# A change to a kernel

A Trainium2 kernel in raw Bass. Each change is traced through the code before it is run; then its result is given, and at the end why.

## The inputs

The reference program's inputs, by name, type and shape:

~~~text
x: float32 [2, 1024, 256]
cond_1024: float32 [2, 256]
L0_cond_router_w: float32 [8, 256]
L0_cond_router_t_w: float32 [8, 256]
L0_cond_router_bias: float32 [8]
L0_cond_sw1: float32 [512, 256]
L0_cond_sw3: float32 [512, 256]
L0_cond_sw2: float32 [256, 512]
L0_cond_rw1: float32 [8, 128, 256]
L0_cond_rw2: float32 [8, 256, 128]
L0_attn_inproj_f: float32 [256, 1024]
L0_attn_conv_w_f: float32 [512, 4]
L0_attn_conv_b_f: float32 [512]
L0_attn_xproj_f: float32 [512, 48]
L0_attn_dt_w_f: float32 [16, 512]
L0_attn_dt_b_f: float32 [512]
L0_attn_Alog_f: float32 [512, 16]
L0_attn_Dp_f: float32 [512]
L0_attn_outproj_f: float32 [512, 256]
L0_attn_inproj_b: float32 [256, 1024]
L0_attn_conv_w_b: float32 [512, 4]
L0_attn_conv_b_b: float32 [512]
L0_attn_xproj_b: float32 [512, 48]
L0_attn_dt_w_b: float32 [16, 512]
L0_attn_dt_b_b: float32 [512]
L0_attn_Alog_b: float32 [512, 16]
L0_attn_Dp_b: float32 [512]
L0_attn_outproj_b: float32 [512, 256]
L0_attn_gate_w: float32 [512, 256]
L0_attn_gate_b: float32 [256]
L0_attn_proj_w: float32 [256, 256]
L0_attn_proj_b: float32 [256]
L0_ffn_phi: float32 [256, 64, 32]
L0_ffn_W: float32 [64, 256, 256]
L0_ffn_b: float32 [64, 256]
~~~

## The kernel

This version passes the check below. Parts that the changes do not touch are left out, as marked.

~~~python
import itertools
from contextlib import ExitStack
import numpy as np
import concourse.bass as bass
from concourse import mybir
F32 = mybir.dt.float32
F32R = mybir.dt.float32r
ALU = mybir.AluOpType
ACT = mybir.ActivationFunctionType
AX_X = mybir.AxisListType.X
P = 128
BATCH, SEQ, DM = 2, 1024, 256
TOKENS = BATCH * SEQ
CT = 512
KC = DM // P
SHARED, EXPERTS, EXPERT_H, TOP_K = 512, 8, 128, 2
SU = SHARED // P
UNITS = SU + EXPERTS
def split_products(nc, out, lhs, rhs, first, last):
    for i, (x, y) in enumerate(((0, 0), (0, 1), (1, 0))):
        mm = nc.tensor.matmul(out, lhs[x], rhs[y], start=first and i == 0, stop=last and i == 2)
    return mm
def wait(eng, semaphore, value):
    if isinstance(value, int) and value <= 0:
        return
    eng.wait_ge(semaphore, value)
def moe_phase(nc, a, cond, ahead):
    with ExitStack() as ctx:
        def sb(name, shape, dtype=F32):
            return ctx.enter_context(nc.sbuf_tensor("moe_" + name, shape, dtype))
        def ps(name, shape):
            return ctx.enter_context(nc.psum_tensor("moe_" + name, shape, F32))
        def sem(name):
            return ctx.enter_context(nc.semaphore("moe_" + name))
# ... lines 35 to 63 left out
        bias = sb("bias", [P, EXPERTS])
# ... lines 65 to 94 left out
        pieces = [flat.rearrange("p (d t c) -> p d t c", d=DC // KC, t=TAPS)
# ... lines 96 to 100 left out
        def _(sp):
            def load_raw(d):
                wait(sp, fold_done, len(pieces) * d)
                sp.dma_start(raw[:], a["inwu"][d]).then_inc(raw_in, 16)
                sp.dma_start(rw1[:].rearrange("p k c -> p (k c)"), a["convw"][d].partition_broadcast(P)).then_inc(raw_in, 16)
            def store_folded(d):
                sp.wait_ge(fold_done, len(pieces) * (d + 1))
                for i, piece in enumerate(pieces):
                    half, c = divmod(i, KC)
                    sp.dma_start(ahead.fold[d][:, half * DC // 2:(half + 1) * DC // 2, c], piece).then_inc(ahead.folded, 16)
            for dst, src in ((temb, a["temb_T"]), (rout_t, a["router_t_T"]), (rout, a["router_T"])):
                sp.dma_start(dst[:], src).then_inc(loaded_router, 16)
            for c in range(NC):
                sp.dma_start(xT[:, :, c * CT:(c + 1) * CT], a["xT"][:, :, c * CT:(c + 1) * CT]).then_inc(loaded_x[c], 16)
            sp.dma_start(bias[:], a["router_bias"].partition_broadcast(P)).then_inc(loaded_tri, 16)
            for dst, src in ((tri, a["tri"]), (ident, a["ident"])):
                sp.dma_start(dst[:], src).then_inc(loaded_tri, 16)
            for i, (dst, src) in enumerate(((sw1, a["sw1T"]), (sw3, a["sw3T"]), (sw2, a["sw2T"]), (rw1, a["rw1T"]),
                                            (rw2, a["rw2T"]))):
# ... lines 120 to 125 stand in the diff
                b, h = divmod(c, CB)
                if c == 2:
# ... lines 128 to 136 stand in the diff
                                 ).then_inc(stored[0][cc], 16)
                    sp.wait_ge(turned_back, KC * c + cc + 1)
                    sp.dma_start(cond[2 * b + 1, :, cc, (CB - 1 - h) * CT:(CB - h) * CT], rev_sb[:, cc, :]
                                 ).then_inc(stored[1][cc], 16)
                if c < 2:
                    store_folded(c)
                if c == 0:
                    load_raw(1)
            for slot in stored[0] + stored[1]:
                sp.wait_ge(slot, 16 * NC)
        @block.tensor
        def _(pe):
            pe.wait_ge(loaded_router, 3 * 16)
            pe.wait_ge(wide_made, 1)
            for b in range(BATCH):
                for k in range(KC):
                    mm = nc.tensor.matmul(t_part[:, b, :], temb_wide[:, k, b, :], rout_t[:, k, :],
                                          start=(k == 0), stop=(k == KC - 1))
            mm.then_inc(t_done, 1)
            for t in range(NT):
                if t % (CT // P) == 0:
                    pe.wait_ge(loaded_x[t * P // CT], 16)
                for k in range(KC):
                    mm = nc.tensor.matmul(logits[:, t, :], xT[:, k, t * P:(t + 1) * P], rout[:, k, :],
                                          start=(k == 0), stop=(k == KC - 1))
            mm.then_inc(logits_done, 1)
            pe.wait_ge(ident_done, 1)
            def chunk(c, first_chunk=False):
                xs = [[x_s[i][:, k, bass.ds(c * CT, CT)] for i in range(2)] for k in range(KC)]
                def hidden(u):
# ... lines 167 to 176 left out
                    for k in range(KC):
                        mm = split_products(nc, value, [w[:, k, u * P:(u + 1) * P] for w in w1_s], xs[k], k == 0, k == KC - 1)
                    mm.then_inc(first_done, 1)
                    if u < SU:
                        for k in range(KC):
                            mm = split_products(nc, factor, [w[:, k, u * P:(u + 1) * P] for w in w3_s], xs[k],
                                                k == 0, k == KC - 1)
                    else:
                        for t in range(CT // P):
                            for i in range(2):
                                gates = comb_s[i][:, t, u - SU:u - SU + 1].to_broadcast([P, P])
                                mm = nc.tensor.matmul(factor[:, t * P:(t + 1) * P], gates, ident_s[:],
                                                      start=(i == 0), stop=(i == 1))
                    mm.then_inc(first_done, 1)
                def project(u):
# ... lines 192 to 194 left out
                    for cc in range(KC):
                        if u == 0:
                            wait(pe, second_read, KC * c)
                        mm = split_products(nc, second[:, cc, :], [w[:, u, cc * P:(cc + 1) * P] for w in w2_s],
                                            [h[:, u % HB, :] for h in hid_s], u == 0, u == UNITS - 1)
                        if u == UNITS - 1:
                            mm.then_inc(second_done, 1)
                        elif cc == KC - 1:
                            mm.then_inc(hid_used, 1)
# ... lines 204 to 213 left out
        def _(act):
            def high(s):
# ... lines 216 to 221 left out
                nc.scalar.activation(part(s, 0), SPLITS[s][0], ACT.Copy).then_inc(high_done, 1)
# ... lines 223 to 225 left out
            nc.scalar.activation(ident_s[:], ident[:], ACT.Copy).then_inc(ident_done, 1)
            act.wait_ge(summed, 1)
            nc.scalar.activation(prob[:], score[:], ACT.Sigmoid).then_inc(probs_done, 1)
            def high_hidden(c, u):
# ... lines 230 to 232 left out
                else:
                    wait(act, second_done, KC * c)
                nc.scalar.activation(hid_s[0][:, u % HB, :], hid[:, u % 2, :], ACT.Copy).then_inc(hid_high, 1)
            def chunk(c, first_chunk=False):
                for u in range(UNITS):
                    act.wait_ge(first_done, 2 * (UNITS * c + u) + 1)
                    act.wait_ge(hid_done, UNITS * c + u + 2)
                    nc.scalar.activation(act_h[:, u % 2, :], first[:, u % 3, 0, :],
                                         ACT.Silu if u < SU else ACT.Gelu).then_inc(act_done, 1)
# ... lines 242 to 246 left out
                for cc in range(KC):
# ... lines 248 to 250 left out
                    nc.scalar.activation(out_sb[:, cc, :], second[:, cc, :], ACT.Copy,
                                         scale=1.0 / (1 + TOP_K)).then_inc(second_read, 1)
# ... lines 253 to 271 left out
        def _(dve):
# ... lines 273 to 309 left out
            def chunk(c):
                wait(dve, first_done, 2 * UNITS * c)
# ... lines 312 to 320 left out
                for u in range(UNITS):
                    dve.wait_ge(first_done, 2 * (UNITS * c + u) + 2)
                    dve.wait_ge(act_done, UNITS * c + u + 1)
                    wait(dve, hid_split, UNITS * c + u - 1)
                    nc.vector.tensor_tensor(hid[:, u % 2, :], act_h[:, u % 2, :], first[:, u % 3, 1, :],
                                            ALU.mult).then_inc(hid_done, 1)
# ... lines 327 to 329 left out
                for cc in range(KC):
                    dve.wait_ge(second_read, KC * c + cc + 1)
                    wait(dve, stored[1][cc], 16 * c)
# ... lines 333 to 336 left out
DIN, NST, DTR, TAPS = 512, 16, 16, 4
DC = DIN // P
GROUPS = 2 * BATCH
HALVES = SEQ // CT
D32 = 32
NG, NJ, NI = P // D32, NST * D32 // P, P // D32
# ... lines 343 to 345 left out
REPS = 5
# ... lines 347 to 349 left out
IWR = 2
# ... lines 351 to 361 left out
def pe_chores(k, p, r):
    n = k + 1
    more, done = n < GROUPS, k > 0
# ... lines 365 to 395 left out
class GateLoads:
    def __init__(self, nc, ctx):
        self.weights = ctx.enter_context(nc.sbuf_tensor("gate_weights", [P, 2 * KC, DM], F32))
        self.bias = ctx.enter_context(nc.sbuf_tensor("gate_bias", [P, KC], F32))
        self.loaded = ctx.enter_context(nc.semaphore("gate_loaded"))
    def load(self, sp, a):
        for dst, name in ((self.weights, "gatew"), (self.bias, "gateb")):
            sp.dma_start(dst[:], a[name]).then_inc(self.loaded, 16)
class FirstLoads:
    def __init__(self, nc, ctx, fold):
        def sb(name, shape):
            return ctx.enter_context(nc.sbuf_tensor("scan_" + name, shape, F32))
        self.fold = fold
        self.inwz = sb("inwz", [P, KC, DIN])
        self.inwf = sb("inwf", [P, IWR, KC, TAPS, P])
        self.xw = sb("xw", [P, 2, DC, XROWS])
        self.dtw = sb("dtw", [DTR + 1, 2, DIN])
# ... lines 413 to 427 stand in the diff
    def load_tokens(self, sp, cond, k):
        sp.dma_start(self.xin[k % 2][:, :, TAPS - 1:], cond[k]).then_inc(self.xin_in[k % 2], 16)
def mamba_phase(nc, a, cond, bc_rows, dd_rows, y_all, ahead):
    with ExitStack() as ctx:
        def sb(name, shape):
            return ctx.enter_context(nc.sbuf_tensor("scan_" + name, shape, F32))
        def ps(name, shape):
# ... lines 435 to 442 stand in the diff
        ident, sel = sb("ident", [P, P]), sb("sel", [P, D32])
        diag = sb("diag", [P, 2, DC, P])
        half_cb = sb("half_cb", [P, 2, DC])
        uc = sb("uc", [P, 2, DC, SEQ])
        sz = sb("sz", [P, SEQ])
        dbl = sb("dbl", [XROWS, SEQ])
        dd = sb("dd", [P, 2, SEQ])
        rep = sb("rep", [P, REPS, 2, SEQ])
        bc = sb("bc", [P, NJ, 2, SEQ])
# ... lines 452 to 457 stand in the diff
        vecs, inwz_in, inwf_in, xin_in = ahead.vecs, ahead.inwz_in, ahead.inwf_in, ahead.xin_in
        consts_in, outw_in, zeroed, halved, neg_done, diag_done = (sem(n) for n in (
            "consts_in", "outw_in", "zeroed", "halved", "neg_done", "diag_done"))
# ... lines 461 to 466 stand in the diff
        rep_in = [sem(f"rep_in{i}") for i in range(REPS)]
        da_done, scan_done, dbu_done = sem("da_done"), sem("scan_done"), sem("dbu_done")
        hc_done, pool_hc_done = sem("hc_done"), sem("pool_hc_done")
        ysum_done, yg_done, yo_stored = sem("ysum_done"), sem("yg_done"), sem("yo_stored")
        USES = bank_uses()
        def ready(eng, *key):
            bank, use = USES[key]
            eng.wait_ge(bank_ready[bank], use)
            return pb[:, bank, :], bank_free[bank]
# ... lines 476 to 481 stand in the diff
        block = ctx.enter_context(nc.Block())
        @block.sync
        def _(sp):
            def store_rows(k):
                freed(sp, *(("x", k, h) for h in range(HALVES)))
                sp.dma_start(bc_rows[k], dbl[BC_LO:BC_LO + 2 * NST, :]).then_inc(bc_out, 16)
            def load_rows(k, j):
                sp.wait_ge(bc_out, 16 * (k + 1))
                if k > 0:
                    end = UPP * (DC * k - 1) + NI * (j + 1)
                    sp.wait_ge(dbu_done, end)
# ... lines 493 to 499 stand in the diff
                sp.dma_start(dd_rows[w % 2], dd[:]).then_inc(dd_out, 16)
            def load_rep(w, i):
                sp.wait_ge(dd_out, 16 * (w + 1))
                e = NI * w + i
                if e >= REPS:
                    old_w, old_i = divmod(e - REPS, NI)
                    last = UPP * old_w + NI * (NJ - 1) + old_i
                    sp.wait_ge(da_done, last + 1)
# ... lines 508 to 514 stand in the diff
                ahead.load_u_weights(sp, q)
            def store_out(k, h):
                freed(sp, *(("o", k, cc, h) for cc in range(KC)))
                sp.dma_start(y_all[k][:, :, h * CT:(h + 1) * CT], yo[:]).then_inc(yo_stored, 16)
            def z_used(k):
                for h in range(HALVES):
                    bank, use = USES["z", k, DC - 1, h]
# ... lines 522 to 539 stand in the diff
                    w = DC * k + p
                    if p == 0 and k > 0:
                        load_rows(k, NJ - 1)
                        store_out(k - 1, 0)
                    nxt = {1: DC * n + IWR, 2: DC * (n + 1)}.get(p, PERIODS)
                    if nxt < PERIODS:
                        load_u_weights(nxt)
                    if p == DC - 1 and n < GROUPS:
                        store_rows(n)
# ... lines 549 to 557 left out
                    if p == 0 and k > 0:
                        store_out(k - 1, 1)
                        sp.dma_start(outw[:], a["outw"][k % 2]).then_inc(outw_in, 16)
# ... lines 561 to 569 left out
                store_out(GROUPS - 1, h)
            sp.wait_ge(yo_stored, 16 * HALVES * GROUPS)
        @block.tensor
        def _(pe):
            def claim(key):
                bank, use = USES[key]
                wait(pe, bank_free[bank], use - 1)
                return pb[:, bank, :], bank_ready[bank]
            def in_proj(k, dc, h, part=None):
# ... lines 579 to 585 stand in the diff
                out = pb[:, bank, :]
                taps = range(TAPS) if part is None else range(TAPS // 2 * part, TAPS // 2 * (part + 1))
                for t in taps:
                    for c in range(KC):
                        mm = nc.tensor.matmul(out, inwf[:, q % IWR, c, t, :], xin[k % 2][:, c, h * CT + t:h * CT + t + CT],
# ... lines 591 to 599 stand in the diff
                mm.then_inc(done, 1)
            def step_size(k, dc, h):
                out, done = claim(("t", k, dc, h))
                freed(pe, *(("x", k, i) for i in range(HALVES)))
                nc.tensor.matmul(out, dtw[:, k % 2, dc * P:(dc + 1) * P], dbl[0:DTR + 1, h * CT:(h + 1) * CT],
                                 start=True, stop=True).then_inc(done, 1)
            def z_gate(k, dc, h):
                out, done = claim(("z", k, dc, h))
                pe.wait_ge(inwz_in, 16 * (k + 1))
                for c in range(KC):
                    mm = nc.tensor.matmul(out, inwz[:, c, dc * P:(dc + 1) * P],
                                          xin[k % 2][:, c, TAPS - 1 + h * CT:TAPS - 1 + (h + 1) * CT],
                                          start=(c == 0), stop=(c == KC - 1))
                mm.then_inc(done, 1)
            def out_proj(k, cc, h):
                out, done = claim(("o", k, cc, h))
                pe.wait_ge(yg_done, DC * (k + 1))
                pe.wait_ge(outw_in, 16 * (k + 1))
                for dc in range(DC):
                    mm = nc.tensor.matmul(out, outw[:, dc, cc * P:(cc + 1) * P], uc[:, k % 2, dc, h * CT:(h + 1) * CT],
                                          start=(dc == 0), stop=(dc == DC - 1))
                mm.then_inc(done, 1)
            def skip(k, dc):
                wait(pe, yg_done, DC * k + dc)
# ... lines 624 to 626 left out
            def add_states(s0):
# ... lines 628 to 630 left out
                        pe.wait_ge(pool_hc_done, by_pool(s + 1))
                    else:
                        pe.wait_ge(hc_done, by_dve(s + 1))
                last = s0 % UPP == UPP - NI
                for h in range(HALVES):
                    for i in range(NI):
                        mm = nc.tensor.matmul(ysum[i * D32:(i + 1) * D32, h, :], sel[:],
                                              hc[:, (s0 + i) % HCR, h * CT:(h + 1) * CT],
                                              start=False, stop=last, tile_position=(0, i * D32))
# ... lines 640 to 648 stand in the diff
                for p in range(DC):
                    for r in range(NJ):
                        for kind, *args in pe_chores(k, p, r):
                            does[kind](*args)
                        add_states(UPP * (DC * k + p) + NI * r)
            for kind, *args in BACK:
                does[kind](*args)
        @block.scalar
        def _(act):
            def conv(k, dc, h):
                x, _ = ready(act, "u", k, dc, h)
                if k >= 2 and dc == 0 and h == 0:
                    for hh in range(HALVES):
                        for cc in range(KC):
                            bank, use = USES["o", k - 2, cc, hh]
                            act.wait_ge(bank_ready[bank], use)
                own = uc[:, k % 2, dc, h * CT:(h + 1) * CT]
                n = HALVES * (DC * k + dc) + h
# ... lines 667 to 672 stand in the diff
                    wait(act, bc_out, 16 * k)
                    nc.scalar.activation(dbl[:, h * CT:(h + 1) * CT], x[0:XROWS, :], ACT.Identity, bias=one_row[:]
                                         ).then_inc(free, 1)
            def step_in(k, dc):
                w = DC * k + dc
                wait(act, dd_out, 16 * w)
                for h in range(HALVES):
                    x, free = ready(act, "t", k, dc, h)
                    nc.scalar.activation(dd[:, 0, h * CT:(h + 1) * CT], x, ACT.Abs).then_inc(soft, 1)
                    nc.scalar.activation(dd[:, 1, h * CT:(h + 1) * CT], x, ACT.Relu).then_inc(free, 1)
            def step_exp(w):
# ... lines 684 to 690 stand in the diff
                x, _ = ready(act, "z", k, dc, h)
                wait(act, yg_done, DC * k + dc)
                nc.scalar.activation(sz[:, h * CT:(h + 1) * CT], x, ACT.Tanh, scale=0.5).then_inc(thz_done, 1)
            def decay(s):
                w, r = divmod(s, UPP)
                i, e = r % NI, NI * w + r % NI
                if r < NI:
                    act.wait_ge(rep_in[e % REPS], 16 * (e // REPS + 1))
# ... lines 699 to 701 left out
                        act.wait_ge(scan_done, old + 1)
                    else:
                        act.wait_ge(hc_done, by_dve(old + 1))
                k, dc = divmod(w, DC)
                nc.scalar.activation(hs[:, s % HSR, :], rep[:, e % REPS, 0, :], ACT.Exp,
                                     scale=neg_a[:, k % 2, NI * dc + i, r // NI:r // NI + 1]).then_inc(da_done, 1)
            def out_rows(k, cc, h):
                n = HALVES * k + h
# ... lines 710 to 722 stand in the diff
            act.wait_ge(neg_done, 2)
            for w in range(PERIODS):
                k, p = divmod(w, DC)
                for r in range(UPP):
                    decay(UPP * w + r)
                    if w + 1 < PERIODS and r == STEP_IN_AT:
                        step_in(*divmod(w + 1, DC))
                    if r == TANH_Z_AT:
# ... lines 731 to 746 left out
        def _(pool):
            def inputs(s):
                w, r = divmod(s, UPP)
                j, e = r // NI, NI * w + r % NI
                if r < NI:
                    pool.wait_ge(rep_in[e % REPS], 16 * (e // REPS + 1))
                if w % DC == 0 and r % NI == 0:
                    pool.wait_ge(bc_in[j], 2 * 16 * (w // DC + 1))
                wait(pool, scan_done, s - DBR + 1)
                nc.gpsimd.tensor_tensor(dbu[:, s % DBR, :], rep[:, e % REPS, 1, :], bc[:, j, 0, :], ALU.mult
                                        ).then_inc(dbu_done, 1)
            def weigh(s):
# ... lines 759 to 783 stand in the diff
                    inputs(s)
# ... lines 785 to 793 stand in the diff
        @block.vector
        def _(dve):
            def conv(k, dc, h):
                n = HALVES * (DC * k + dc) + h
                dve.wait_ge(sig_done, n + 1)
                x, free = ready(dve, "u", k, dc, h)
                own = uc[:, k % 2, dc, h * CT:(h + 1) * CT]
                nc.vector.scalar_tensor_tensor(own, x, vec[:, k % 2, 0, dc:dc + 1], own, ALU.add, ALU.mult
                                               ).then_inc(free, 1)
            def gate_in(k, dc, h):
                dve.wait_ge(thz_done, HALVES * (DC * k + dc) + h + 1)
                x, free = ready(dve, "z", k, dc, h)
                own = sz[:, h * CT:(h + 1) * CT]
                nc.vector.scalar_tensor_tensor(own, own, 1.0, x, ALU.add, ALU.mult).then_inc(free, 1)
            def gate_out(w):
# ... lines 809 to 812 left out
            def scan(s):
                dve.wait_ge(da_done, s + 1)
                dve.wait_ge(dbu_done, s + 1)
                if pool_unit(s):
                    wait(dve, ysum_done, s - HCR + 1)
# ... lines 818 to 820 left out
            def weigh(s):
                w, r = divmod(s, UPP)
                dve.wait_ge(scan_done, s + 1)
                if w % DC == 0:
                    dve.wait_ge(bc_in[r // NI], 2 * 16 * (w // DC + 1))
                wait(dve, ysum_done, s - HCR + 1)
                nc.vector.tensor_tensor(hc[:, s % HCR, :], hs[:, s % HSR, :], bc[:, r // NI, 1, :], ALU.mult
                                        ).then_inc(hc_done, 1)
# ... lines 829 to 837 stand in the diff
                    scan(UPP * w + r)
                    if w > 0 and r == GATE_OUT_AT:
                        gate_out(w - 1)
                    if r == GATE_IN_AT:
                        for h in range(HALVES):
                            gate_in(k, p, h)
                    if (p, r) in CONV_AT and k + 1 < GROUPS:
                        conv(k + 1, *CONV_AT[p, r])
                    if not pool_unit(UPP * w + r):
                        weigh(UPP * w + r)
            gate_out(PERIODS - 1)
def mamba_inputs(i):
    g = {k[8:]: np.asarray(v) for k, v in i.items() if k.startswith("L0_attn_")}
    def both(f):
        return np.stack([f(g, "_f"), f(g, "_b")])
    def by_partition(v):
        return v.reshape(2, DC, P).transpose(2, 0, 1)
    def x_weights(w):
# ... lines 856 to 862 stand in the diff
        "convw": both(lambda g, d: g["conv_w" + d].reshape(DC, P, TAPS).transpose(0, 2, 1).reshape(-1)),
        "xw": both(lambda g, d: x_weights(g["xproj" + d])).transpose(1, 0, 2, 3),
# ... lines 865 to 871 stand in the diff
NCH = NP // CT
MT = SEQ // P
JT = CT // P
XPT = P // SLOTS
FAR = 1.0e30
def mix_phase(nc, a, y_all, x1_rows, x1_stored, kept, gates):
    xt_s, xm_s = kept["xt_s"], kept["xm_s"]
    with ExitStack() as ctx:
        def sb(name, shape):
            return ctx.enter_context(nc.sbuf_tensor("mix_" + name, shape, F32))
        def ps(name, shape):
            return ctx.enter_context(nc.psum_tensor("mix_" + name, shape, F32))
        def sem(name):
            return ctx.enter_context(nc.semaphore("mix_" + name))
# ... lines 886 to 916 left out
        def piece_low(engine, eng, u):
            b, cc = divmod(u, KC)
            eng.wait_ge(xt_high, u + 1)
            engine.tensor_tensor(xt_s[1][:, cc, b, :], xm_t[:, cc, b, :], xt_s[0][:, cc, b, :].bitcast(F32), ALU.subtract
                                 ).then_inc(xt_low, 1)
        def mix(engine, eng, c):
            for k in range(KC):
                eng.wait_ge(gate_done, KC * c + k + 1)
                eng.wait_ge(dif_done, KC * c + k + 1)
                engine.tensor_tensor(dif[:, c, k, :], dif[:, c, k, :], gate[:, c % 2, k, :], ALU.mult
                                        ).then_inc(mul_done, 1)
            for k in range(KC):
                eng.wait_ge(mul_done, KC * c + k + 1)
                if c >= 2:
                    eng.wait_ge(proj_mm, KC * (c - 1))
                engine.tensor_tensor(y[:, c % 2, k, :], dif[:, c, k, :], backward(yb, k, c), ALU.add
                                        ).then_inc(y_done, 1)
        TG = MT // 2
        block = ctx.enter_context(nc.Block())
        @block.sync
        def _(sp):
            for c in range(NC):
# ... lines 939 to 944 left out
                if c == 0:
                    gates.load(sp, a)
                    for dst, name in ((pw, "projw"), (prb, "projb"), (rv, "temb_T"), (kept["ident"], "ident")):
                        sp.dma_start(dst[:], a[name]).then_inc(loaded_c, 16)
# ... lines 949 to 960 left out
        def _(pe):
            def gate_sums(c):
# ... lines 963 to 965 left out
                for cc in range(KC):
                    for k in range(2 * KC):
                        rhs = yf[:, k, c * CT:(c + 1) * CT] if k < KC else backward(yb, k - KC, c)
                        mm = nc.tensor.matmul(pg[:, c % 2, cc, :], gw[:, k, cc * P:(cc + 1) * P], rhs,
                                              start=(k == 0), stop=(k == 2 * KC - 1))
                    mm.then_inc(gate_mm, 1)
            def project(c):
                pe.wait_ge(y_done, KC * (c + 1))
                for cc in range(KC):
                    if c >= 1:
                        pe.wait_ge(res_done, KC * (c - 1) + cc + 1)
                    for k in range(KC):
                        mm = nc.tensor.matmul(pp[:, cc, :], pw[:, k, cc * P:(cc + 1) * P], y[:, c % 2, k, :],
                                              start=(k == 0), stop=(k == KC - 1))
                    mm.then_inc(proj_mm, 1)
            def turn(g):
                b, kind, j = g // (2 * TG), g // TG % 2, g % TG
# ... lines 983 to 988 left out
                for q in range(4):
                    cc, m = q % 2, 2 * j + q // 2
                    src = x1[:, cc, b * SEQ:(b + 1) * SEQ] if kind == 0 else xm_t[:, cc, b, :]
                    mm = nc.tensor.transpose(tr[:, g % 2, q * P:(q + 1) * P], src[:, m * P:(m + 1) * P], kept["ident"][:])
# ... lines 993 to 1008 left out
        def _(act):
# ... lines 1010 to 1027 left out
            def turned_out(g):
                b, kind, j = g // (2 * TG), g // TG % 2, g % TG
# ... lines 1030 to 1172 left out
def ffn_phase(nc, a, x1_rows, kept, out):
    xt_s, xm_s, half_sum, phi, phi_s, ident = (kept[n] for n in ("xt_s", "xm_s", "half_sum", "phi", "phi_s", "ident"))
    loaded_phi, phi_split = kept["loaded_phi"], kept["phi_split"]
    with ExitStack() as ctx:
        def sb(name, shape, dtype=F32):
            return ctx.enter_context(nc.sbuf_tensor("ffn_" + name, shape, dtype))
        def ps(name, shape):
            return ctx.enter_context(nc.psum_tensor("ffn_" + name, shape, F32))
        def sem(name):
            return ctx.enter_context(nc.semaphore("ffn_" + name))
# ... lines 1183 to 1251 left out
        def _(pe):
# ... lines 1253 to 1274 left out
            def gather(c, m, b):
# ... lines 1276 to 1279 left out
                for cc in range(KC):
                    mm = split_products(nc, sl[:, b, cc, :], [x[:, b, m, cc * P:(cc + 1) * P] for x in xm_s],
                                        [w[:, m % 2, :] for w in tanh_s], m == 0, m == MT - 1)
                mm.then_inc(slots_step, 1)
            def turn(c, m, b, first):
                pe.wait_ge(exp_done, 2 * (MT * c + m) + b + 1)
                bank = oy if first and b == 1 else tb
# ... lines 1287 to 1294 left out
                for j in range(JT):
                    mm = nc.tensor.transpose(bank[:, j * P:(j + 1) * P], ex[:, m % 2, b, j * P:(j + 1) * P], ident[:])
# ... lines 1297 to 1301 left out
            def experts(c, j, first):
# ... lines 1303 to 1313 left out
                bank = oy if j % 2 == 0 else tb
                for b in range(BATCH):
                    for k in range(KC):
                        for n in range(XPT):
                            mm = nc.tensor.matmul(bank[n * SLOTS:(n + 1) * SLOTS, b * DM:(b + 1) * DM],
# ... lines 1319 to 1338 left out
        def _(act):
# ... lines 1340 to 1344 left out
            def chunk(c, final=False):
                for m in range(MT):
# ... lines 1347 to 1358 left out
                    for b in range(BATCH):
                        nc.scalar.activation(ex[:, m % 2, b, :], lsb[:, m % 2, b, :], ACT.Exp,
                                             bias=nmax[:, bass.ds(c + 1, 1), m, b],
# ... lines 1362 to 1367 left out
                for cc in range(KC):
                    nc.scalar.activation(slots[:, 0, cc, :], sl[:, 0, cc, :], ACT.Identity, scale=-0.5,
                                         bias=half_sum[:, cc, 0:1]).then_inc(sl_act, 1)
                if not final:
                    act.wait_ge(loaded_phi, 16 * (c + 2))
                    act.wait_ge(l_done, BATCH * MT * (c + 1))
                    nc.scalar.activation(phi_s[0][:], phi[:], ACT.Copy).then_inc(phi_high, 1)
# ... lines 1375 to 1384 left out
        def _(dve):
# ... lines 1386 to 1390 left out
            def turn_out(c, m, first):
                dve.wait_ge(et_turned, 2 * (MT * c + m) + 2)
                wait(dve, out_done, MT * (c - 1) + m + 1)
                bank = oy if first else tb
                nc.vector.tensor_copy(et[:, 1, :, m * P:(m + 1) * P], bank[:].rearrange("p (j s) -> p j s", j=JT)
                                      ).then_inc(et_dve, 1)
            def add_output(c, m, last=False):
                dve.wait_ge(out_done, MT * c + m + 1)
                dve.wait_ge(alpha_done, MT * c + m + 1)
                bank = (oy, tb)[m % 2] if last else oy
# ... lines 1401 to 1404 left out
            def chunk(c, first=False, final=False):
                for m in range(MT):
# ... lines 1407 to 1416 left out
                    wait(dve, split_done, 2 * t)
# ... lines 1418 to 1422 left out
                    wait(dve, slots_step, 2 * (t - 1))
# ... lines 1424 to 1430 left out
                wait(dve, y_mm, JT * c)
# ... lines 1432 to 1442 left out
                for j in range(JT):
                    dve.wait_ge(y_mm, JT * c + j + 1)
                    bank = oy if j % 2 == 0 else tb
# ... lines 1446 to 1460 left out
            for m in range(MT):
# ... lines 1462 to 1464 left out
                for b in range(BATCH):
                    last = nc.vector.scalar_tensor_tensor(xres[:, m % 2, b, :], acc[:, m, b, :], rden[:, m, b:b + 1],
                                                          xres[:, m % 2, b, :], ALU.mult, ALU.add)
                last.then_inc(res_done, 1)
def ffn_inputs(i):
    g = {k: np.asarray(v) for k, v in i.items()}
    w = g["L0_ffn_W"].reshape(NP // P, XPT, KC, P, DM).transpose(0, 3, 1, 2, 4)
    b = g["L0_ffn_b"].reshape(NP // P, XPT, 1, DM)
    return {
        "phi": rows(g["L0_ffn_phi"].reshape(DM, NP)), "ew": np.ascontiguousarray(w),
        "ebias": np.broadcast_to(b, (NP // P, XPT, SLOTS, DM)).reshape(NP // P, P, DM).transpose(1, 0, 2),
# ... lines 1476 to 1482 stand in the diff
def rows(w, k=P):
    w = np.asarray(w)
    return np.ascontiguousarray(w.reshape(w.shape[0] // k, k, -1).transpose(1, 0, 2))
def moe_inputs(i):
    g = {k: np.asarray(v) for k, v in i.items()}
    return {
        "xT": rows(g["x"].reshape(TOKENS, DM).T), "temb_T": rows(g["cond_1024"].T),
        "router_T": rows(g["L0_cond_router_w"].T), "router_t_T": rows(g["L0_cond_router_t_w"].T),
# ... lines 1491 to 1495 left out
def mix_and_ffn(nc, a, y_all, x1_rows, out, gates):
    with ExitStack() as ctx:
        kept = {name: ctx.enter_context(nc.sbuf_tensor(name, shape, F32)) for name, shape in (
# ... lines 1499 to 1502 left out
        for name, shape in (("xt_s", [P, KC, BATCH, SEQ]), ("xm_s", [P, BATCH, MT, DM]), ("phi_s", [P, KC, CT])):
            kept[name] = [ctx.enter_context(nc.sbuf_tensor(f"{name}{i}", shape, F32R)) for i in range(2)]
        for name in ("loaded_phi", "phi_split"):
            kept[name] = ctx.enter_context(nc.semaphore(name))
# ... lines 1507 to 1509 left out
def build(nc, a, out):
    cond = nc.dram_tensor("cond", [GROUPS, P, KC, SEQ], F32).ap()
    bc_rows = nc.dram_tensor("bc_rows", [GROUPS, 2 * NST, SEQ], F32).ap()
    dd_rows = nc.dram_tensor("dd_rows", [2, P, 2, SEQ], F32).ap()
    fold = nc.dram_tensor("fold", [2, P, DC, KC, TAPS, P], F32).ap()
    y_all = nc.dram_tensor("y_all", [GROUPS, P, KC, SEQ], F32).ap()
    x1_rows = nc.dram_tensor("x1_rows", [P, BATCH, MT, DM], F32).ap()
    with ExitStack() as outer:
        with ExitStack() as ctx:
            ahead = FirstLoads(nc, ctx, fold)
# ... lines 1520 to 1534 left out
~~~

## The check

Each version is built for the chip and then run in the instruction-level simulator with its race detector on. The run must end, and the outputs must be finite and agree with the reference within bounds. A version can fail by a data race, a semaphore race, a deadlock, NaN or inf, wrong values, a read of memory that it has not written, or a refusal by the build. The simulator fills memory that was never written with NaN and refuses most reads of bytes that still belong to an earlier tile. The race detector takes semaphore waits and drains, with what follows from them, as order. Queue order serves between TensorE's matmuls and transposes, except in the row-tile case below; on another engine it does not order a compute instruction's write after an earlier compute instruction's read, whatever the distance. It also counts as data races, when nothing orders them, two engines on one PSUM bank and 32-partition quadrant, reads included; two matmuls from different row tiles of one tiling mode into one bank and quadrant; and two Pool instructions in which different Q7 cores both read or both write the same 16 partitions, the cores being counted from each operand's start partition. A wait on an engine's compute instruction covers its earlier compute instructions. Most reads of SBUF or PSUM bytes last written under another tensor's name are refused, padding included.

## Change 1, to the kernel above

~~~diff
--- before.py
+++ after.py
@@ -120,6 +120,7 @@
                 sp.dma_start(dst[:], src).then_inc(loaded_w[i], 16)
             ahead.load_vectors(sp, a)
             ahead.load_z_weights(sp, a, 0)
+            ahead.load_raw_weights(sp, a)
             sp.wait_ge(split_done, len(SPLITS))
             load_raw(0)
             for c in range(NC):
@@ -128,9 +129,6 @@
                     for cc in range(KC):
                         sp.wait_ge(stored[0][cc], 2 * 16)
                     ahead.load_tokens(sp, cond, 0)
-                    sp.wait_ge(ahead.folded, 2 * len(pieces) * 16)
-                    for q in range(IWR):
-                        ahead.load_u_weights(sp, q)
                 for cc in range(KC):
                     sp.wait_ge(second_read, KC * c + cc + 1)
                     sp.dma_start(cond[2 * b, :, cc, h * CT:(h + 1) * CT], out_sb[:, cc, :]
@@ -413,15 +411,19 @@
         self.vec = sb("vec", [P, 2, 2, DC])
         self.neg_a = sb("neg_a", [P, 2, DC * NI, NJ])
         self.one_row = sb("one_row", [XROWS, 1])
+        self.taps = sb("taps", [P, DC, TAPS])
         self.xin = [sb("xin0", [P, KC, TAPS - 1 + SEQ])]
         self.vecs, self.inwz_in, self.folded = (ctx.enter_context(nc.semaphore("scan_" + n)) for n in ("vecs", "inwz_in", "folded"))
         self.inwf_in = [ctx.enter_context(nc.semaphore(f"scan_inwf_in{i}")) for i in range(IWR)]
         self.xin_in = [ctx.enter_context(nc.semaphore(f"scan_xin_in{i}")) for i in range(2)]
     def load_vectors(self, sp, a):
-        for dst, name in ((self.vec, "vecs"), (self.neg_a, "alog"), (self.one_row, "one_row"), (self.xw, "xw"), (self.dtw, "dtw")):
+        for dst, name in ((self.vec, "vecs"), (self.neg_a, "alog"), (self.one_row, "one_row"), (self.xw, "xw"), (self.dtw, "dtw"),
+                          (self.taps, "taps")):
             sp.dma_start(dst[:], a[name]).then_inc(self.vecs, 16)
     def load_z_weights(self, sp, a, k):
         sp.dma_start(self.inwz[:], a["inwz"][k % 2]).then_inc(self.inwz_in, 16)
+    def load_raw_weights(self, sp, a):
+        sp.dma_start(self.inwf[:, 0].rearrange("p k d c -> p k (d c)"), a["inwu"][0]).then_inc(self.inwf_in[0], 16)
     def load_u_weights(self, sp, q):
         k, dc = divmod(q, DC)
         sp.dma_start(self.inwf[:, q % IWR], self.fold[k % 2][:, dc]).then_inc(self.inwf_in[q % IWR], 16)
@@ -435,8 +437,8 @@
             return ctx.enter_context(nc.psum_tensor("scan_" + name, shape, F32))
         def sem(name):
             return ctx.enter_context(nc.semaphore("scan_" + name))
-        inwz, inwf, xw, dtw, vec, neg_a, one_row = (ahead.inwz, ahead.inwf, ahead.xw, ahead.dtw, ahead.vec, ahead.neg_a,
-                                                    ahead.one_row)
+        inwz, inwf, xw, dtw, vec, neg_a, one_row, taps = (ahead.inwz, ahead.inwf, ahead.xw, ahead.dtw, ahead.vec, ahead.neg_a,
+                                                          ahead.one_row, ahead.taps)
         ahead.xin.append(sb("xin1", [P, KC, TAPS - 1 + SEQ]))
         xin = ahead.xin
         outw = sb("outw", [P, DC, DM])
@@ -452,6 +454,7 @@
         dbu = sb("dbu", [P, DBR, SEQ])
         hc = sb("hc", [P, HCR, SEQ])
         yo = sb("yo", [P, KC, CT])
+        u0 = hc[:].rearrange("p s t -> p (s t)")[:, 0:DC * (TAPS + SEQ)].rearrange("p (d t) -> p d t", d=DC)
         ysum = ps("ysum", [P, HALVES, CT])
         hs = ps("hs", [P, HSR, SEQ])
         pb = ps("pb", [P, 2, CT])
@@ -461,6 +464,7 @@
         bank_ready = [sem(f"bank_ready{i}") for i in range(2)]
         bank_free = [sem(f"bank_free{i}") for i in range(2)]
         th_done, sig_done, thz_done = sem("th_done"), sem("sig_done"), sem("thz_done")
+        u0_zeroed, u0_done, conv0, uc0_done = sem("u0_zeroed"), sem("u0_done"), sem("conv0"), sem("uc0_done")
         bc_out = sem("bc_out")
         bc_in = [sem(f"bc_in{j}") for j in range(NJ)]
         soft, delta_done, du_done, dd_out = sem("soft"), sem("delta_done"), sem("du_done"), sem("dd_out")
@@ -476,6 +480,22 @@
         def freed(eng, *keys):
             for bank in range(2):
                 wait(eng, bank_free[bank], max((USES[key][1] for key in keys if USES[key][0] == bank), default=0))
+        def u_weights_at(q):
+            return 16 * (q // IWR - q % IWR)
+        def wait_uc(eng, k, dcs):
+            if k == 0:
+                eng.wait_ge(uc0_done, dcs[-1] + 1)
+            else:
+                freed(eng, *(("u", k, dc, h) for dc in dcs for h in range(HALVES)))
+        def step_add(engine, eng, w):
+            eng.wait_ge(soft, (HALVES + 2) * (w + 1))
+            freed(eng, *(("t", *divmod(w, DC), h) for h in range(HALVES)))
+            engine.tensor_tensor(dd[:, 0, :], dd[:, 0, :], dd[:, 1, :], ALU.add).then_inc(delta_done, 1)
+        def step_du(engine, eng, w):
+            k, dc = divmod(w, DC)
+            eng.wait_ge(delta_done, w + 1)
+            wait_uc(eng, k, [dc])
+            engine.tensor_tensor(dd[:, 1, :], dd[:, 0, :], uc[:, k % 2, dc, :], ALU.mult).then_inc(du_done, 1)
         def wait_hc(eng, s):
             wait(eng, hc_done, by_dve(s))
             wait(eng, pool_hc_done, by_pool(s))
@@ -493,7 +513,7 @@
                     wait_hc(sp, end)
                 for i in range(2):
                     src = bc_rows[k][i * NST + NG * j:i * NST + NG * (j + 1), :]
-                    sp.dma_start(bc[:, j, i, :], src.unsqueeze(1).to_broadcast([NG, D32, SEQ])).then_inc(bc_in[j], 16)
+                    sp.dma_start(bc[:, j, i, :], src.unsqueeze(0).to_broadcast([D32, NG, SEQ])).then_inc(bc_in[j], 16)
             def store_step(w):
                 sp.wait_ge(delta_done, w + 1)
                 sp.wait_ge(du_done, w + 1)
@@ -508,7 +528,7 @@
                     sp.wait_ge(dbu_done, last + 1)
                 src = dd_rows[w % 2][i * D32:(i + 1) * D32].rearrange("d k t -> d (k t)")
                 sp.dma_start(rep[:, e % REPS].rearrange("p k t -> p (k t)"),
-                             src.unsqueeze(0).to_broadcast([NG, D32, 2 * SEQ])).then_inc(rep_in[e % REPS], 16)
+                             src.unsqueeze(1).to_broadcast([D32, NG, 2 * SEQ])).then_inc(rep_in[e % REPS], 16)
             def load_u_weights(q):
                 bank, use = USES["u", *divmod(q - IWR, DC), HALVES - 1]
                 sp.wait_ge(bank_ready[bank], use)
@@ -522,18 +542,19 @@
                     sp.wait_ge(bank_ready[bank], use)
             for dst, name in ((ident, "ident"), (sel, "sel")):
                 sp.dma_start(dst[:], a[name]).then_inc(consts_in, 16)
-            sp.dma_start(outw[:], a["outw"][0]).then_inc(outw_in, 16)
-            for q in range(IWR, DC):
-                load_u_weights(q)
-            ahead.load_tokens(sp, cond, 1)
-            for q in range(DC, DC + IWR):
-                load_u_weights(q)
             store_rows(0)
-            for j in range(NJ):
-                load_rows(0, j)
+            load_rows(0, 0)
             store_step(0)
             for i in range(NI):
                 load_rep(0, i)
+            for j in range(1, NJ):
+                load_rows(0, j)
+            sp.dma_start(outw[:], a["outw"][0]).then_inc(outw_in, 16)
+            ahead.load_tokens(sp, cond, 1)
+            bank, use = USES["u", 0, DC - 1, HALVES - 1]
+            sp.wait_ge(bank_ready[bank], use)
+            for q in range(DC, DC + IWR):
+                ahead.load_u_weights(sp, q)
             for k in range(GROUPS):
                 n = k + 1
                 for p in range(DC):
@@ -579,7 +600,7 @@
                 q = DC * k + dc
                 if part in (None, 0):
                     out, _ = claim(("u", k, dc, h))
-                    pe.wait_ge(inwf_in[q % IWR], 16 * (q // IWR + 1))
+                    pe.wait_ge(inwf_in[q % IWR], u_weights_at(q))
                     pe.wait_ge(xin_in[k % 2], 16 * (k // 2 + 1))
                     pe.wait_ge(zeroed, 2)
                 bank = USES["u", k, dc, h][0]
@@ -591,9 +612,15 @@
                                               start=(t == 0 and c == 0), stop=(t == TAPS - 1 and c == KC - 1))
                 if part in (None, 1):
                     mm.then_inc(bank_ready[bank], 1)
+            def first_in_proj(dc, h):
+                out, done = claim(("u", 0, dc, h))
+                for c in range(KC):
+                    mm = nc.tensor.matmul(out, inwf[:, 0, c, dc, :], xin[0][:, c, TAPS - 1 + h * CT:TAPS - 1 + (h + 1) * CT],
+                                          start=(c == 0), stop=(c == KC - 1))
+                mm.then_inc(done, 1)
             def x_proj(k, h):
                 out, done = claim(("x", k, h))
-                freed(pe, *(("u", k, dc, h) for dc in range(DC)))
+                wait_uc(pe, k, range(DC))
                 for dc in range(DC):
                     mm = nc.tensor.matmul(out[0:XROWS, :], xw[:, k % 2, dc, :], uc[:, k % 2, dc, h * CT:(h + 1) * CT],
                                           start=(dc == 0), stop=(dc == DC - 1))
@@ -640,9 +667,14 @@
                         if h == HALVES - 1:
                             mm.then_inc(ysum_done, 1)
             does = {"u": in_proj, "x": x_proj, "t": step_size, "z": z_gate, "o": out_proj, "skip": skip}
-            pe.wait_ge(vecs, 5 * 16)
+            pe.wait_ge(vecs, 6 * 16)
+            pe.wait_ge(inwf_in[0], 16)
+            pe.wait_ge(xin_in[0], 16)
             for kind, *args in FRONT:
-                does[kind](*args)
+                if kind == "u":
+                    first_in_proj(*args[1:])
+                else:
+                    does[kind](*args)
             pe.wait_ge(consts_in, 2 * 16)
             pe.wait_ge(diag_done, 2 * DC)
             for k in range(GROUPS):
@@ -667,6 +699,14 @@
                 nc.scalar.activation(own, x, ACT.Tanh, scale=0.5, bias=half_cb[:, k % 2, dc:dc + 1]).then_inc(th_done, 1)
                 act.wait_ge(th_done, n + 1)
                 nc.scalar.activation(own, own, ACT.Copy, scale=0.5, bias=0.5).then_inc(sig_done, 1)
+            def first_conv(dc, h):
+                x, free = ready(act, "u", 0, dc, h)
+                nc.scalar.activation(u0[:, dc, TAPS - 1 + h * CT:TAPS - 1 + (h + 1) * CT], x, ACT.Copy).then_inc(u0_done, 1)
+                nc.scalar.activation(uc[:, 0, dc, h * CT:(h + 1) * CT], x, ACT.Identity, scale=taps[:, dc, TAPS - 1:TAPS],
+                                     bias=vec[:, 0, 0, dc:dc + 1]).then_inc(free, 1)
+            def first_silu(dc):
+                act.wait_ge(conv0, (TAPS - 1) * (dc + 1))
+                nc.scalar.activation(uc[:, 0, dc, :], uc[:, 0, dc, :], ACT.Silu).then_inc(uc0_done, 1)
             def copy_rows(k):
                 for h in range(HALVES):
                     x, free = ready(act, "x", k, h)
@@ -684,7 +724,8 @@
                 act.wait_ge(soft, (HALVES + 2) * w + HALVES)
                 nc.scalar.activation(dd[:, 0, :], dd[:, 0, :], ACT.Exp, scale=-1.0).then_inc(soft, 1)
             def step_ln(w):
-                nc.scalar.preload_act_table_set("natural_log_exp_and_others")
+                if w > 0:
+                    nc.scalar.preload_act_table_set("natural_log_exp_and_others")
                 act.wait_ge(soft, (HALVES + 2) * w + HALVES + 1)
                 nc.scalar.activation(dd[:, 0, :], dd[:, 0, :], ACT.Ln, bias=1.0).then_inc(soft, 1)
             def gate_tanh(k, dc, h):
@@ -710,13 +751,17 @@
                 wait(act, yo_stored, 16 * n)
                 x, free = ready(act, "o", k, cc, h)
                 nc.scalar.activation(yo[:, cc, :], x, ACT.Copy, scale=0.5).then_inc(free, 1)
-            act.wait_ge(vecs, 5 * 16)
+            act.wait_ge(vecs, 6 * 16)
             nc.scalar.activation(neg_a[:], neg_a[:], ACT.Exp).then_inc(neg_done, 1)
             act.wait_ge(halved, 1)
             for dc in range(DC):
                 for h in range(HALVES):
-                    conv(0, dc, h)
+                    first_conv(dc, h)
+                if dc > 0:
+                    first_silu(dc - 1)
+            first_silu(DC - 1)
             copy_rows(0)
+            nc.scalar.preload_act_table_set("natural_log_exp_and_others")
             step_in(0, 0)
             step_exp(0)
             step_ln(0)
@@ -759,25 +804,14 @@
                 pool.wait_ge(scan_done, s + 1)
                 nc.gpsimd.tensor_tensor(hc[:, s % HCR, :], hc[:, s % HCR, :], bc[:, s % UPP // NI, 1, :], ALU.mult
                                         ).then_inc(pool_hc_done, 1)
-            def step_add(w):
-                pool.wait_ge(soft, (HALVES + 2) * (w + 1))
-                freed(pool, *(("t", *divmod(w, DC), h) for h in range(HALVES)))
-                nc.gpsimd.tensor_tensor(dd[:, 0, :], dd[:, 0, :], dd[:, 1, :], ALU.add).then_inc(delta_done, 1)
-            def step_du(w):
-                k, dc = divmod(w, DC)
-                pool.wait_ge(delta_done, w + 1)
-                freed(pool, *(("u", k, dc, h) for h in range(HALVES)))
-                nc.gpsimd.tensor_tensor(dd[:, 1, :], dd[:, 0, :], uc[:, k % 2, dc, :], ALU.mult).then_inc(du_done, 1)
             nc.gpsimd.memset(ahead.xin[0][:, :, 0:TAPS - 1], 0.0).then_inc(zeroed, 1)
             nc.gpsimd.memset(xin[1][:, :, 0:TAPS - 1], 0.0).then_inc(zeroed, 1)
             pool.wait_ge(consts_in, 2 * 16)
-            pool.wait_ge(vecs, 5 * 16)
+            pool.wait_ge(vecs, 6 * 16)
             for d in range(2):
                 for dc in range(DC):
                     nc.gpsimd.tensor_scalar(diag[:, d, dc, :], ident[:], vec[:, d, 1, dc:dc + 1], None, ALU.mult
                                             ).then_inc(diag_done, 1)
-            step_add(0)
-            step_du(0)
             for w in range(PERIODS):
                 for r in range(UPP):
                     s = UPP * w + r
@@ -785,9 +819,9 @@
                     if s >= POOL_LAG and pool_unit(s - POOL_LAG):
                         weigh(s - POOL_LAG)
                     if w + 1 < PERIODS and r == ADD_AT:
-                        step_add(w + 1)
+                        step_add(nc.gpsimd, pool, w + 1)
                     if w + 1 < PERIODS and r == DU_AT:
-                        step_du(w + 1)
+                        step_du(nc.gpsimd, pool, w + 1)
             for s in range(UNITS_ALL - POOL_LAG, UNITS_ALL):
                 if pool_unit(s):
                     weigh(s)
@@ -829,9 +863,17 @@
             nc.vector.tensor_scalar(half_cb[:], vec[:, :, 0, :], 0.5, None, ALU.mult).then_inc(halved, 1)
             dve.wait_ge(neg_done, 1)
             nc.vector.tensor_scalar(neg_a[:], neg_a[:], -1.0, None, ALU.mult).then_inc(neg_done, 1)
+            nc.vector.memset(u0[:, :, 0:TAPS - 1], 0.0).then_inc(u0_zeroed, 1)
+            dve.wait_ge(u0_zeroed, 1)
             for dc in range(DC):
-                for h in range(HALVES):
-                    conv(0, dc, h)
+                dve.wait_ge(u0_done, HALVES * (dc + 1))
+                freed(dve, *(("u", 0, dc, h) for h in range(HALVES)))
+                for t in range(TAPS - 1):
+                    wait(dve, conv0, (TAPS - 1) * dc + t)
+                    nc.vector.scalar_tensor_tensor(uc[:, 0, dc, :], u0[:, dc, t:t + SEQ], taps[:, dc, t:t + 1],
+                                                   uc[:, 0, dc, :], ALU.mult, ALU.add).then_inc(conv0, 1)
+            step_add(nc.vector, dve, 0)
+            step_du(nc.vector, dve, 0)
             for w in range(PERIODS):
                 k, p = divmod(w, DC)
                 for r in range(UPP):
@@ -856,7 +898,7 @@
         wide = np.zeros((DIN, XROWS), np.float32)
         wide[:, :DTR], wide[:, BC_LO:] = w[:, :DTR], w[:, DTR:]
         return rows(wide)
-    alog = both(lambda g, d: g["Alog" + d].reshape(DC, NI, D32, NJ, NG).transpose(4, 2, 0, 1, 3).reshape(P, DC * NI, NJ))
+    alog = both(lambda g, d: g["Alog" + d].reshape(DC, NI, D32, NJ, NG).transpose(2, 4, 0, 1, 3).reshape(P, DC * NI, NJ))
     inw = both(lambda g, d: rows(g["inproj" + d]))
     return {
         "inwu": inw[:, :, :, :DIN], "inwz": inw[:, :, :, DIN:],
@@ -865,7 +907,7 @@
         "dtw": both(lambda g, d: np.concatenate([g["dt_w" + d], g["dt_b" + d][None]])).transpose(1, 0, 2),
         "outw": both(lambda g, d: rows(g["outproj" + d])),
         "vecs": np.stack([by_partition(both(lambda g, d: g[n + d])) for n in ("conv_b", "Dp")], axis=2),
-        "alog": alog.transpose(1, 0, 2, 3),
+        "alog": alog.transpose(1, 0, 2, 3), "taps": rows(g["conv_w_f"]),
     }
 NEXP, SLOTS = 64, 32
 NP = NEXP * SLOTS
@@ -1476,7 +1518,7 @@
     }
 CONST = {
     "ident": np.eye(P, dtype=np.float32),
-    "sel": np.tile(np.eye(D32, dtype=np.float32), (P // D32, 1)),
+    "sel": np.repeat(np.eye(D32, dtype=np.float32), P // D32, axis=0),
     "one_row": np.eye(XROWS, dtype=np.float32)[:, DTR:DTR + 1],
     "tri": np.broadcast_to(np.tril(np.ones((EXPERTS, EXPERTS), np.float32), -1)[None], (P, EXPERTS, EXPERTS)),
 }
~~~

### Trace

1. Hunks, in order.
- moe SP: `ahead.load_raw_weights(sp, a)` added, which fills `inwf` slot 0 and adds 16 to `inwf_in[0]`. At `c == 2` the wait on `ahead.folded` and two `load_u_weights` are removed.
- FirstLoads: new `taps` tensor, a sixth `vecs` DMA, and `load_raw_weights`.
- mamba: `u0`, a view of `hc`; semaphores `u0_zeroed, u0_done, conv0, uc0_done`; helpers `u_weights_at`, `wait_uc`, `step_add`, `step_du`.
- SP: broadcasts of `bc` and `rep` change their partition order; the front loads are reordered.
- PE: new inwf counts, `first_in_proj`, `wait_uc` in `x_proj`, `vecs` 6*16.
- ACT: `first_conv` and `first_silu` replace `conv(0, ...)`; the table preload moves.
- Pool: step 0's add and du go to DVE.
- DVE: memset of `u0`, three taps per `dc`, then step 0.
- Host: `alog`, `taps`, `sel`.

2. Do raw weights fit slot 0? `inwf[:, 0]` is [P, 2, 4, 128], flattened to [P, 2, 512]. `a["inwu"][0]` is [P, 2, 512], as `raw` receives. `first_in_proj` reads `inwf[:, 0, c, dc, :]`, columns 128*dc onward of slice c. That is the right block.

3. Counts on `inwf_in`. Slot 0 gets the raw load (16), then q=4 (32), q=6 (48). Slot 1 gets q=5 (16), q=7 (32). `16 * (q // IWR - q % IWR)` gives q=4: 32, q=5: 16, q=6: 48, q=7: 32. These agree. The reload of slot 0 by q=4 follows `sp.wait_ge(bank_ready[bank], use)` for ("u", 0, 3, 1); a wait on a PE instruction covers earlier PE reads.

4. With the `folded` wait gone, who orders the `fold` stores before q=4 and q=5 read `fold[1]`? `store_folded(1)` issues at c=1, and the printed SP code then waits only on `stored`. The Trainium skill's DMA page says two DMAs on one queue are not ordered, and that only the full completion count shows that data landed. Printed lines show no other wait on `folded`. However, `build` lines 1520 to 1534 and much of moe are left out. Also, DVE's first mamba instruction, `tensor_scalar(half_cb[:], vec[:, :, 0, :], ...)`, reads DMA-loaded `vec` with no wait printed in that function, so some order at the phase boundary is out of sight. This is a possible race, not a certain one.

5. The new partition order. `rep` is now [D32, NG], so p = 4*d + n. `bc` is [D32, NG, SEQ], also 4*d + n. `alog` transposes (DC, NI, D32, NJ, NG) by (2, 4, 0, 1, 3), giving D32 then NG. `sel` by `np.repeat(eye, 4, axis=0)` has row 4*d + n equal to eye row d. All four are consistent.

6. Values of the first convolution. Tap t multiplies `u0[:, dc, t:t + SEQ]` with three leading zeros, and ACT gives tap 3 plus `vec[:, 0, 0, dc]`. The folded form read `xin` at offset t, so the alignment is the same. `rows(conv_w_f)` is [P, DC, TAPS], matching. Silu then equals the earlier x * sigmoid(x). The scalar and bias operands are [P, 1] fp32 in SBUF, legal on both engines.

7. Are `u0` bytes safe inside `hc`? It needs 4*1028 = 4112 words, so HCR of at least 5; HCR is in left-out lines. The memset covers columns 0 to 2, ACT columns 3 to 1026; the last read ends at column 1025 (2 + 1024 - 1). Later DVE writes to `hc` follow `eng.wait_ge(delta_done, w + 1)` on DVE's own `step_add`, which covers the earlier tap reads. Pool's `weigh` waits on `scan_done`, later on DVE still. The name is `hc` throughout.

8. The `uc` chain for dc=0: ACT's Identity increments `bank_free`; DVE waits `u0_done` 2 and `freed`, then `conv0` 0, 1, 2 between taps; `first_silu(0)` waits `conv0` 3, and `uc0_done` becomes 1. For dc=3 it waits 12 and gives 4. `x_proj` waits 4. `step_du` at w=0 waits 1, Pool's at w=1 waits 2. PE's reuse of a bank waits on the second ACT read, which covers the first. No cycle: ACT runs the convolution of dc+1 before the silu of dc, and from ACT DVE's taps need only `u0_done` and `bank_free`, both from `first_conv`.

9. SP's reordered front: `store_rows(0)`, one `load_rows`, `store_step(0)` on DVE's `delta_done` 1 and `du_done` 1, then reps, the other three `load_rows`, outw, tokens and q=4, q=5. DVE's step 0 needs ACT's `soft` 4 and PE's t, which need only loads already issued in moe. The front completes. `vecs` is 6*16 at PE, ACT and Pool, matching six DMAs, and DVE first reads `taps` after `u0_done`, which follows ACT's own `vecs` wait.

10. Which semaphores did the removed `conv(0, dc, h)` feed? On ACT, `conv` ends with `.then_inc(th_done, 1)`, `act.wait_ge(th_done, n + 1)`, then `.then_inc(sig_done, 1)`, with `n = HALVES * (DC * k + dc) + h`. HALVES = 1024/512 = 2 and DC = 4. Group 0 used n = 0 to 7 and left both semaphores at 8. Now group 0 runs `first_conv`, which increments `u0_done` and `free`, and `first_silu`, which increments `uc0_done`. Neither touches `th_done` or `sig_done`.

11. Does any line compensate? `conv` stands in the diff as context with `th_done, n + 1` unchanged, and `n` is in an unchanged printed line. DVE's `conv` also keeps `dve.wait_ge(sig_done, n + 1)` with the same `n`. For the first call of group 1, (1, 0, 0), n = 8. ACT's Tanh takes `th_done` from 0 to 1, then ACT waits for 9 on its own in-order queue. Every later `th_done` increment stands behind that wait. In the passing code the count after call n was exactly n + 1, so a ninth increment has no printed source.

12. Who reaches it? `if (p, r) in CONV_AT and k + 1 < GROUPS: conv(k + 1, *CONV_AT[p, r])` sends DVE into group 1 during k=0, waiting on `sig_done` 9. Even if every call of groups 1 to 3 ran first, no order could give it, since each call's wait is eight short. ACT's calling lines are left out, but `sig_done` has no other printed producer, so DVE stops whichever way. ACT stopped means no further `da_done`, so scans, PE and SP stop too.

13. Weighing. The stall at `th_done` 9 with value 1, and `sig_done` 9 behind it, holds on every schedule and rests on printed lines. The `folded` race of step 4 would be met earlier if real, but depends on unseen lines and on the phase boundary. Layout, values and aliasing closed, apart from HCR. The forecast is a hang in group 0's loop when the convolution for group 1 begins.

Verdict before the run: it deadlocks (chance of passing: 3 in 100).

### Result

The version deadlocked.

~~~text
DeadlockException: Deadlock detected!
simulate(): machine quiescent with 9 timeline(s) still parked — deadlock:
  Core 0: ACT waits for an instruction of its own.
  The program has branches, so an instruction said to be still to come may never run.
  Core 0: ACT is stuck at I-3548 (Activation, kernel.py:701): scan_th_done (Sem153) is 1 and must be >= 9. ACT I-3557 (Activation, kernel.py:699) would add 1, but comes 5 instructions after this wait, on the same engine; 22 more instructions would add to it.
  Core 0: PL is stuck at I-4588 (TensorTensor, kernel.py:801): scan_scan_done (Sem175) is 14 and must be >= 15. DVE I-5532 (TensorScalarPtr, kernel.py:853) would add 1, but comes 5 instructions after I-5524, where DVE is stuck; 241 more instructions would add to it.
  Core 0: DVE is stuck at I-5524 (EventSemaphore, just before kernel.py:835): scan_sig_done (Sem154) is 0 and must be >= 9. ACT I-3548 (Activation, kernel.py:701) would add 1, but ACT is stuck at it; 23 more instructions would add to it.
  Core 0: PE is stuck at I-2022 (EventSemaphore, just before kernel.py:664): scan_hc_done (Sem177) is 8 and must be >= 9. DVE I-5529 (TensorTensor, kernel.py:861) would add 1, but comes 3 instructions after I-5524, where DVE is stuck; 167 more instructions would add to it.
  Core 0: SP is stuck at I-1484 (Ev
~~~

## Trying a fix

Steps 10 to 12 found this: ACT's `scan_th_done` is 1 against 9, DVE's `scan_sig_done` 0 against 9. Both `conv` counts must drop group 0's eight. Step 4's missing `ahead.folded` wait is mended too.

~~~diff
--- before.py
+++ after.py
@@ -143,4 +143,5 @@
             for slot in stored[0] + stored[1]:
                 sp.wait_ge(slot, 16 * NC)
+            sp.wait_ge(ahead.folded, 2 * len(pieces) * 16)
         @block.tensor
         def _(pe):
@@ -696,5 +697,5 @@
                             act.wait_ge(bank_ready[bank], use)
                 own = uc[:, k % 2, dc, h * CT:(h + 1) * CT]
-                n = HALVES * (DC * k + dc) + h
+                n = HALVES * (DC * (k - 1) + dc) + h
                 nc.scalar.activation(own, x, ACT.Tanh, scale=0.5, bias=half_cb[:, k % 2, dc:dc + 1]).then_inc(th_done, 1)
                 act.wait_ge(th_done, n + 1)
@@ -829,5 +830,5 @@
         def _(dve):
             def conv(k, dc, h):
-                n = HALVES * (DC * k + dc) + h
+                n = HALVES * (DC * (k - 1) + dc) + h
                 dve.wait_ge(sig_done, n + 1)
                 x, free = ready(dve, "u", k, dc, h)
~~~

Call (1, 0, 0) now has n = 0, so ACT waits for `th_done` 1 and DVE for `sig_done` 1; each later call adds one to both. The `folded` wait stands after both `store_folded` calls and cannot block on a store not yet issued. The main risk is a fault beyond group 0 that the deadlock hid, such as a wrong value or a race in left-out lines; the printed counts on `inwf_in` agree. Chance of passing: 83 in 100.

The patched version passed the check.

The run confirms the new base of `n` and shows no second fault; it was not on a chip. The last two hunks cure the hang and give up none of the change. The first brings back order that no run showed to be needed. "Must drop" is too strong: eight more increments on each semaphore would also serve.

## Why change 1 failed

An in-order engine cannot pass a wait whose remaining increments stand behind it on that engine. The rule comes from the code and the message. In the passing kernel the calls `conv(0, dc, h)` protected these lines, because they gave both semaphores the base that `n` assumes. The wait would stay unmet on a chip as well, so a run there would hang (not run).

The trace in hindsight. The forecast was right, by the true cause; steps 10 and 11 decided it. Groups 1 to 3 make 24 calls, which matches 1 done, I-3557 and 22 more.

One sentence of step 12 is false: had every call of groups 1 to 3 run first, `sig_done` would have reached 24, past the 9 that DVE needs. What withholds those increments is ACT's own wait on `th_done`, behind which they all stand. Likewise, step 11's ninth increment of `th_done` does have a printed source, the later calls of `conv`, but they come after the wait. The forecast does not rest on either sentence. Step 4's "waits only on `stored`" is false too: after `store_folded(1)` the SP loop of moe still waits on `second_read` and `turned_back`, although neither counts the `fold` stores.

Step 4's doubt about `folded` was not borne out in the failing run. ACT had passed the Tanh of (1, 0, 0), which needs PE's `in_proj` and so the q=4 load from `fold[1]`, and the message, as far as it is printed, reports no race. The patched version adds a wait there, so its pass does not test the doubt. Step 7 left HCR open because of left-out lines; the patched version was built and passed, so the view fits. Step 12 rested partly on ACT's left-out calling lines, and the message confirms that ACT reached the call.

To carry over. When one group's producer is replaced by new code with its own semaphores, recount every absolute wait value on the old semaphores that later groups still use, since the removed increments were part of their base.
